# A change to a kernel

A Trainium2 kernel in raw Bass. Each change is traced through the code before it is run; then its result is given, and at the end why.

## The inputs

From the reference program:

~~~python
kernel_name = 'mk_rec_standalone_d1_rec_r8_6bdfae'
_drawn_inputs = setup_inputs
def setup_inputs(seed: int=0):
    np.random.seed(seed)
    _w = jnp.asarray
    def _rec_inputs():
        import jax
        import jax.numpy as jnp
        _rk = jax.random.key(seed)
        r_M = -0.00340659 + 1.00146 * jax.random.normal(jax.random.fold_in(_rk, 1), (512, 512), jnp.float32)
        r_mask = jax.random.bernoulli(jax.random.fold_in(_rk, 2), 0.8999, (1, 512, 6250))
        return (r_M, r_mask)
    r_M, r_mask = _rec_inputs()
    def _L0_rec_setup():
        import jax, jax.numpy as jnp
        import numpy as np
        HEADS = 8
        DIM_HEADS = 64
        LN_EPS = 1e-05
        def layer_norm(x):
            mu = jnp.mean(x, axis=-1, keepdims=True)
            var = jnp.var(x, axis=-1, keepdims=True)
            return (x - mu) / jnp.sqrt(var + LN_EPS)
        key = jax.random.key(seed)
        ks = jax.random.split(key, 12)
        e, n, M_dim, d = (256, 6250, 512, 256)
        inner = HEADS * DIM_HEADS
        s = lambda fan: 1.0 / np.sqrt(fan)
        return {'M': jax.random.normal(ks[0], (e, M_dim), jnp.float32), 'x': jax.random.normal(ks[1], (n, d), jnp.float32), 'mask': jax.random.bernoulli(ks[2], 0.9, (1, e, n)), 'Wq': jax.random.normal(ks[3], (inner, M_dim), jnp.float32) * s(M_dim), 'Wkv': jax.random.normal(ks[4], (2 * inner, d), jnp.float32) * s(d), 'bkv': jax.random.normal(ks[5], (2 * inner,), jnp.float32) * 0.01, 'Wo': jax.random.normal(ks[6], (M_dim, inner), jnp.float32) * s(inner), 'bo': jax.random.normal(ks[7], (M_dim,), jnp.float32) * 0.01, 'W1': jax.random.normal(ks[8], (4 * M_dim, M_dim), jnp.float32) * s(M_dim), 'b1': jax.random.normal(ks[9], (4 * M_dim,), jnp.float32) * 0.01, 'W2': jax.random.normal(ks[10], (M_dim, 4 * M_dim), jnp.float32) * s(4 * M_dim), 'b2': jax.random.normal(ks[11], (M_dim,), jnp.float32) * 0.01}
    _L0_rec_all = _L0_rec_setup()
    _L0_rec_in = {k: v for k, v in _L0_rec_all.items() if k in ('x', 'Wq', 'Wkv', 'bkv', 'Wo', 'bo', 'W1', 'b1', 'W2', 'b2')}
    del _L0_rec_all
    return {'r_M': r_M, 'r_mask': r_mask, 'L0_rec_x': _L0_rec_in['x'], 'L0_rec_Wq': _L0_rec_in['Wq'], 'L0_rec_Wkv': _L0_rec_in['Wkv'], 'L0_rec_bkv': _L0_rec_in['bkv'], 'L0_rec_Wo': _L0_rec_in['Wo'], 'L0_rec_bo': _L0_rec_in['bo'], 'L0_rec_W1': _L0_rec_in['W1'], 'L0_rec_b1': _L0_rec_in['b1'], 'L0_rec_W2': _L0_rec_in['W2'], 'L0_rec_b2': _L0_rec_in['b2']}
def setup_inputs(seed=0):
    import zlib
    import numpy as np
    out = dict(_drawn_inputs(seed))
    spreads = {}
    factors = {'L0_rec_bkv': 5.271, 'L0_rec_bo': 5.614, 'L0_rec_b1': 8.0, 'L0_rec_b2': 6.723}
    for name, (base, spread) in spreads.items():
        noise = np.random.default_rng([zlib.crc32(name.encode()), seed]).standard_normal(out[name].shape)
        drawn = base * np.exp(spread * noise) if base else spread * noise
        out[name] = jnp.asarray(drawn.astype(out[name].dtype))
    for name, factor in factors.items():
        out[name] = (out[name] * factor).astype(out[name].dtype)
    return out
~~~

## The kernel

This version passes the check below. Parts that the changes do not touch are left out, as marked.

~~~python
from contextlib import ExitStack
import concourse.bass as bass
from concourse import mybir
from concourse.alu_op_type import AluOpType as ALU
ACT = mybir.ActivationFunctionType
F32 = mybir.dt.float32
F32R = mybir.dt.float32r
BF16 = mybir.dt.bfloat16
U8 = mybir.dt.uint8
P = 128
E = 512
N = 6250
D = 256
DM = 512
INNER = 512
HEADS = 8
DH = 64
FF = 2048
QT = E // P
PAIRS = HEADS // 2
U = 2 * QT
KT = 7
CHUNK = KT * P
CHUNKS = -(-N // CHUNK)
NPAD = CHUNKS * CHUNK
HALF = CHUNK // 2
TV = 2 * KT
FT = FF // P
DC = D // P
MC = DM // P
KEYS_AT = 3
BIG = 2.0 ** 100
EPS = 1e-5
HALVES = [(half, to) for half in range(2) for to in range(2)]
SCALE = DH ** -0.5
TERMS = ((0, 0), (0, 1), (1, 0))
V_SLOTS = -(-KT // 2)
PRE = 2
ACT_COPIES = (0, 1, 2, 4, 6, 8, 10, 12)
TP_USES = (TV + 1) // 3
BODY = PAIRS * U + V_SLOTS + PAIRS
def chunk_schedule(first, last):
    out = []
    def products(p, start, keys, ahead):
        done = start
        parts = [[] for _ in range(KT)]
        for n, k in enumerate(keys):
            parts[KEYS_AT + n].extend([("K", k, 0), ("H", k, 0)])
            parts[KEYS_AT + n + 1].append(("H", k, 1))
            parts[KEYS_AT + n + (1 if n + 1 < len(keys) else 2)].extend([("L", k, 0), ("L", k, 1)])
        while ahead < 2:
            out.append(("T", p, ahead))
            ahead += 1
        if p + 1 < PAIRS:
            out.append(("E", p + 1, start - 1))
        for k in range(KT):
            while ahead < min(TV, 2 * k + 4):
                out.append(("T", p, ahead))
                ahead += 1
            if p + 1 == PAIRS and last and k % 2 == 0 and k // 2 < p:
                out.extend([("G", k // 2, 0), ("B", k // 2, 0), ("D", k // 2, 0)])
            if k == 1:
                out.append(("Z", p, 0))
                if p == 0 and not last:
                    out.append(("X", 0, 0))
                if p > 0 and last:
                    out.append(("O", 0, p - 1))
            if p + 1 < PAIRS and done < U:
                for n in range(2):
                    if done < U:
                        out.extend([("S", p + 1, done)])
                        if done > start:
                            out.append(("E", p + 1, done - 1))
                        done += 1
                    if k == 0 and n == 0:
                        out.extend([("W", p, 0), ("W", p, 1)])
            elif p + 1 < PAIRS and k == KEYS_AT:
                out.append(("E", p + 1, U - 1))
            out.extend(parts[k])
            if ("W", p, 2 * k) not in out:
                out.extend([("W", p, 2 * k), ("W", p, 2 * k + 1)])
    def output(p):
        return [] if first and p < 0 else [("F", p, 0), ("A", p, 0)] + ([("N", p, 0)] if last and p >= 0 else [])
    for p in range(PAIRS):
        keys = (2, 3) if p == 0 else () if p == 1 or last else (PAIRS + p - 2,)
        copy = [] if first and p <= 1 else [("C", p - 2, 0)]
        if p == 1 and not first:
            out.extend([*copy, ("V", 0, 0), ("S", 1, 0), ("T", 0, 0),
                        ("V", 0, 1), *output(-1), ("S", 1, 1), ("E", 1, 0), ("T", 0, 1),
                        ("V", 0, 2), ("S", 1, 2), ("T", 0, 2), ("V", 0, 3), ("E", 1, 1), ("S", 1, 3), ("E", 1, 2)])
            products(0, 4, keys, 3)
            continue
        if first and p == 0:
            for i in range(U):
                out.extend([("S", 0, i)] + ([("V", 0, i // 2)] if i % 2 == 0 else []) + ([("E", 0, i - 1)] if i else []))
                if i in (1, 3):
                    k = keys[i // 2]
                    out.extend([("K", k, 0), ("H", k, 0), ("H", k, 1)])
                if i in (3, 7):
                    k = keys[i // 4]
                    out.extend([("L", k, 0), ("L", k, 1)])
            out.append(("E", 0, U - 1))
            continue
        out.extend([("S", p, 0), *copy, *output(p - 2), ("S", p, 1)])
        if first and p == 1:
            out.extend([("T", 0, 0), ("T", 0, 1), ("E", 1, 0)])
            products(0, 2, keys, 2)
        else:
            out.extend([("T", p - 1, 0), ("T", p - 1, 1), ("E", p, 0)])
            products(p - 1, 2, keys, 2)
    if last:
        tail = PAIRS - 1
        out.extend([("C", tail - 1, 0), *output(tail - 1)])
        products(tail, U, (), 0)
        out.extend([("C", tail, 0), ("Y", 0, 0), *output(tail), ("Y", 0, 1), ("G", tail, 0), ("B", tail, 0), ("D", tail, 0),
                    ("Y", 0, 2), ("R", 0, 0), ("R", 0, 1), ("R", 0, 2), ("Y", 0, 3), ("R", 0, 3)])
    return out
def build(nc, x, mask, mt, mn, wq, wk, wv, bk, bv, wo, bo, w1, b1, w2, b2, out):
    with ExitStack() as ctx:
        def sb(name, shape, dt, where=ctx):
            return where.enter_context(nc.sbuf_tensor(name, shape, dt))
        def psum(name, shape):
            return ctx.enter_context(nc.psum_tensor(name, shape, F32))
        def sem(name):
            return ctx.enter_context(nc.semaphore(name))
        slot = psum("slot", [P, 2, 2, 512])
        tail = psum("tail", [P, 4, 512])
        tp = tail[:, :3]
        outT = tail[:, 3]
        ident = sb("ident", [P, P], F32)
        q2 = [sb("q2_hi", [P, HEADS, E], F32R), sb("q2_lo", [P, HEADS, E], F32R)]
        acc = sb("acc", [P, PAIRS, QT, P], F32)
# ... lines 133 to 159 left out
        pre = att.enter_context(ExitStack())
        mt_raw = sb("mt_raw", [P, MC, E], F32, pre)
        wq_raw = sb("wq_raw", [P, MC, INNER], F32, pre)
        mt2 = [sb("mt_hi", [P, MC, E], F32R, pre), sb("mt_lo", [P, MC, E], F32R, pre)]
        wq2 = [sb("wq_hi", [P, MC, INNER], F32R, pre), sb("wq_lo", [P, MC, INNER], F32R, pre)]
        wk_raw = sb("wk_raw", [P, DC, INNER], F32, pre)
        wv_raw = sb("wv_raw", [P, DC, INNER], F32, pre)
# ... lines 167 to 170 left out
        m_res = sb("m_res", [P, QT, DM], F32)
        w1_raw = sb("w1_raw", [P, 2, MC, P], F32)
        w2_raw = sb("w2_raw", [P, 2, DM], F32)
        ao2 = [sb("ao_hi", [P, PAIRS, E], F32R), sb("ao_lo", [P, PAIRS, E], F32R)]
        w12 = [sb("w1_hi", [P, 2, MC, P], F32R), sb("w1_lo", [P, 2, MC, P], F32R)]
        w22 = [sb("w2_hi", [P, 2, DM], F32R), sb("w2_lo", [P, 2, DM], F32R)]
        norm = sb("norm", [P, QT, DM], F32)
        stats = sb("stats", [P, QT, 6], F32)
        meanvar = sb("meanvar", [P, QT, 2], F32)
        var_eps = sb("var_eps", [P, QT], F32)
        rstd = sb("rstd", [P, QT], F32)
        shift = sb("shift", [P, QT], F32)
        mT2 = [sb("mT_hi", [P, MC, E], F32R), sb("mT_lo", [P, MC, E], F32R)]
        hid = sb("hid", [P, 2, E], F32)
        hid2 = [sb("hid_hi", [P, 2, E], F32R), sb("hid_lo", [P, 2, E], F32R)]
# ... lines 186 to 212 left out
        proj_done, m_ready, ln_step, mres2 = sem("proj_done"), sem("m_ready"), sem("ln_step"), sem("mres2")
        mT_filled, mThi, mTlo = sem("mT_filled"), sem("mThi_s"), sem("mTlo_s")
        w1hi, w1lo, w2hi, w2lo = sem("w1hi_s"), sem("w1lo_s"), sem("w2hi_s"), sem("w2lo_s")
        hid_filled, hidhi, hid_f32, hidlo = sem("hid_filled"), sem("hidhi_s"), sem("hid_f32"), sem("hidlo_s")
        shift_ready, var_kept = sem("shift_ready"), sem("var_kept")
        var_ready, rstd_ready = sem("var_ready"), sem("rstd_ready")
        down_done, z_ready = sem("down_done"), sem("z_ready")
        def in_register(eng, value):
            return value if isinstance(value, int) else eng.to_reg(value)
        def rows(half):
            return slice(DH * half, DH * half + DH)
        def x_taken(c):
            return c + 2
        def q_bank(p):
            return tail[:, p]
        def early(c, p):
            return isinstance(c, int) and c == 0 and 2 <= p < PAIRS
        def key_banks(c, p, j):
            return tail[:, 2 * p - PAIRS:2 * p - PAIRS + 2, :HALF] if early(c, p) else slot[:, j, :, :HALF]
        def slot_use(c, i):
            g = PRE + i if isinstance(c, int) and c == 0 else i
            return g % 2, c * (BODY // 2) + g // 2
        def slot_plan(c, sched):
            plan, i = {}, 0
            for step in sched:
                if step[0] in "SV" or step[0] == "K" and not early(c, step[1]):
                    plan[step] = i
                    i += 1
            return plan
        def pair_no(c, p):
            return c * PAIRS + p
        def tp_use(n, i):
            return i % 3, n * TP_USES + i // 3
        def chunks(eng, body):
            body(0, chunk_schedule(True, False))
            mid = chunk_schedule(False, False)
            with eng.Fori(1, CHUNKS - 1) as c:
                body(c, mid)
            body(CHUNKS - 1, chunk_schedule(False, True))
        def hidden_tiles(eng, body):
            for j in range(2):
                body(0, j)
            with eng.Fori(2, FT - 3, 2) as i:
                for j in range(2):
                    body(i, j)
            for j in range(2):
                body(FT - 2, j)
        def per_head(stat, p):
            v = stat[:, p, :].rearrange("p (h t) -> p t h", h=2)
            return v.unsqueeze(3).to_broadcast([P, QT, 2, DH])
        def head(p, h):
            start = P * (p % PAIRS) + DH * h
            return slice(start, start + DH)
        def by_tile(bank):
            return bank.rearrange("p (k n) -> p k n", k=MC)
        def gather_bank(p):
            return tp[:, 0] if p == PAIRS - 1 else slot[:, p // 2, p % 2]
        def by_head(t):
            return t.rearrange("p t (h d) -> p t h d", h=2)
        block = ctx.enter_context(nc.Block())
        @block.sync
        def _(sp):
            sp.dma_start(wk_raw[:], wk).then_inc(wk_in, 16)
            for b in range(2):
                cols = slice(b * HALF, b * HALF + HALF)
                sp.dma_start(x_raw[:, :, cols], x[0, :, :, cols]).then_inc(x0_in[b], 16)
            for i in range(2):
                part = slice(i * MC // 2, (i + 1) * MC // 2)
                sp.dma_start(mt_raw[:, part], mt[:, part]).then_inc(mt_in[i], 16)
                sp.dma_start(wq_raw[:, part], wq[:, part]).then_inc(wq_in[i], 16)
            sp.dma_start(bk_sb[:], bk).then_inc(bk_in, 16)
            sp.dma_start(mask_raw[:], mask[0]).then_inc(mask_in, 16)
            sp.dma_start(wv_raw[:], wv).then_inc(wv_in, 16)
            sp.dma_start(bv_sb[:], bv).then_inc(bias_in, 16)
            sp.dma_start(b1_sb[:], b1).then_inc(bias_in, 16)
            sp.dma_start(bo_sb[:], bo.to_broadcast([P, DM])).then_inc(bias_in, 16)
            sp.dma_start(b2_sb[:], b2.to_broadcast([P, DM])).then_inc(bias_in, 16)
            for p in range(PAIRS):
                for part, done in enumerate((qhi_done, qlo_done)):
                    sp.wait_ge(done, p + 1)
                    for half in range(2):
                        sp.dma_start(q2[part][rows(1 - half), 2 * p + half].bitcast(F32),
                                     q2[part][rows(half), 2 * p + half].bitcast(F32)).then_inc(q_placed[p], 16)
            with sp.Fori(1, CHUNKS) as c:
                taken, lowered = in_register(sp, x_taken(c - 1)), in_register(sp, c * QT)
# ... lines 298 to 302 left out
                sp.dma_start(mask_raw[:], mask[bass.ds(c, 1)].rearrange("a p k n -> (a p) k n")).then_inc(mask_in, 16)
            j, before = slot_use(CHUNKS - 1, slot_plan(CHUNKS - 1, chunk_schedule(False, True))[("V", 0, V_SLOTS - 1)])
            sp.wait_ge(filled[j], before + 1)
            sp.wait_ge(lower_ready, CHUNKS * QT)
# ... lines 307 to 317 left out
            for t in range(QT):
                sp.wait_ge(z_ready, t + 1)
                sp.dma_start(out[t], norm[:, t]).then_inc(out_done, 16)
            sp.wait_ge(out_done, 16 * QT)
        @block.gpsimd
        def _(pool):
            nc.gpsimd.memset(ident[:], 0.0).then_inc(zeroed, 1)
            nc.gpsimd.memset(total[:], 0.0)
            nc.gpsimd.memset(minus_half[:], -0.5)
            nc.gpsimd.memset(acc[:], 0.0)
            nc.gpsimd.memset(negmax_old[:], 3e38).then_inc(zeroed, 1)
            pool.wait_ge(zeroed, 2)
            nc.gpsimd.affine_select(out=ident[:], in_=ident[:], compare_op=ALU.not_equal, fill=1.0, base=0,
                                    pattern=[[-1, P]], channel_multiplier=1).then_inc(ident_ready, 1)
            def lower_tile(t):
                nc.gpsimd.tensor_scalar(lower[:, t], mask_raw[:, t], -1.0, -BIG, ALU.add, ALU.mult).then_inc(lower_ready, 1)
# ... lines 334 to 340 left out
            def body(c, sched):
                plan = slot_plan(c, sched)
                if isinstance(c, int) and c == CHUNKS - 1:
                    pool.wait_ge(lower_ready, CHUNKS * QT)
                    nc.gpsimd.memset(lower[:, :, N - c * CHUNK:], 2 * BIG).then_inc(lower_ready, 1)
                for step in sched:
                    kind, p, i = step
                    if kind == "Z":
# ... lines 349 to 358 left out
                        nc.gpsimd.tensor_tensor(total[:, p], total[:, p], psumrow[:, p], ALU.add).then_inc(stats_kept, 1)
                        if not isinstance(n, int) or n >= PAIRS:
                            pool.wait_ge(tp_copied[2], (n - PAIRS + 1) * TP_USES + 1)
                        nc.gpsimd.tensor_tensor(by_head(acc[:, p]), by_head(acc[:, p]), per_head(alpha, p), ALU.mult).then_inc(acc_scaled, 1)
# ... lines 363 to 390 left out
            def hidden_lo(i, j):
                pool.wait_ge(hidhi, i + j + 1)
                nc.gpsimd.tensor_tensor(hid2[1][:, j], hid[:, j], hid2[0][:, j], ALU.subtract).then_inc(hidlo, 1)
            def inv_deviation(t, before):
                pool.wait_ge(var_ready, before + t + 1)
                nc.gpsimd.tensor_scalar(var_eps[:, t:t + 1], meanvar[:, t, 1:2], EPS, None, ALU.add).then_inc(var_kept, 1)
                pool.wait_ge(var_kept, before + t + 1)
                nc.gpsimd.tensor_tensor(rstd[:, t:t + 1], var_eps[:, t:t + 1], minus_half[:], ALU.pow).then_inc(rstd_ready, 1)
                pool.wait_ge(rstd_ready, before + t + 1)
                nc.gpsimd.tensor_scalar(shift[:, t:t + 1], meanvar[:, t, 0:1], rstd[:, t:t + 1], -1.0, ALU.mult, ALU.mult).then_inc(shift_ready, 1)
            for t in range(QT):
                inv_deviation(t, 0)
            for t in range(QT):
                pool.wait_ge(m_ready, t + 1)
                nc.gpsimd.tensor_tensor(m_res[:, t], norm[:, t], b2_sb[:], ALU.add).then_inc(mres2, 1)
            hidden_tiles(pool, hidden_lo)
            for t in range(QT):
                inv_deviation(t, QT)
        @block.scalar
        def _(act):
            def keys_hi(p, banks, half):
                nc.scalar.activation(kst[rows(half), 2 * p + half].rearrange("p (b n) -> p b n", b=2),
                                     banks[rows(half)], ACT.Identity, bias=bk_sb[rows(half), p:p + 1]).then_inc(khi_done, 1)
            act.wait_ge(wk_in, 16)
            nc.scalar.copy(wk2[0][:], wk_raw[:]).then_inc(wk_hi, 1)
            for b in range(2):
                cols = slice(b * HALF, b * HALF + HALF)
                act.wait_ge(x0_in[b], 16)
                nc.scalar.copy(x2[0][:, :, cols], x_raw[:, :, cols]).then_inc(xhi_ready, 1)
            for i in range(2):
                part = slice(i * MC // 2, (i + 1) * MC // 2)
                act.wait_ge(mt_in[i], 16)
                nc.scalar.copy(mt2[0][:, part], mt_raw[:, part]).then_inc(mt_hi, 1)
                act.wait_ge(wq_in[i], 16)
                nc.scalar.copy(wq2[0][:, part], wq_raw[:, part]).then_inc(wq_hi, 1)
            act.wait_ge(bk_in, 16)
            for p in range(2):
# ... lines 428 to 430 left out
            for p in range(PAIRS):
# ... lines 432 to 435 left out
                if p == 0:
                    act.wait_ge(wv_in, 16)
                    nc.scalar.copy(wv2[0][:], wv_raw[:]).then_inc(wv_hi, 1)
            def body(c, sched):
                plan = slot_plan(c, sched)
                for step in sched:
# ... lines 442 to 448 left out
                    if kind == "V":
                        j, before = slot_use(c, plan[step])
                        n = min(2, KT - 2 * i)
                        act.wait_ge(filled[j], before + 1)
                        nc.scalar.copy(val[:, 2 * i:2 * i + n], slot[:, j, :n]).then_inc(drained[j], 1)
                    if kind == "H":
                        j = None
# ... lines 456 to 461 left out
                        keys_hi(p % PAIRS, key_banks(c, p, j), i)
                    if kind == "T" and i in ACT_COPIES:
                        n = pair_no(c, p) * TV + i
                        b, before = tp_use(pair_no(c, p), i)
                        act.wait_ge(tp_filled[b], before + 1)
                        if not isinstance(n, int) or n >= 4:
                            act.wait_ge(pv_done, n - 3)
                        nc.scalar.copy(pT[:, (p * TV + i) % 4], tp[:, b]).then_inc(tp_copied[b], 1)
                    if kind == "C":
                        n = pair_no(c, p)
                        act.wait_ge(pv_done, (n + 1) * TV)
                        if not isinstance(n, int) or n >= 1:
                            act.wait_ge(tp_filled[2], n * TP_USES)
                        nc.scalar.copy(outT_sb[:], outT[:]).then_inc(outT_copied, 1)
                    if kind == "B":
                        act.wait_ge(aoT_filled, p + 1)
                        nc.scalar.activation(ao2[0][:, p], gather_bank(p), ACT.Identity, bias=bv_sb[:, p:p + 1]).then_inc(aohi, 1)
                    if kind == "Z":
                        act.wait_ge(drop_ready, pair_no(c, p) + 1)
                        nc.scalar.activation(alpha[:, p % PAIRS], drop[:, p % PAIRS], ACT.Exp).then_inc(alpha_ready, 1)
            chunks(act, body)
            def up_weights_hi(n, j):
                act.wait_ge(w1_in[j], (n - j) * 8 + 16)
                nc.scalar.copy(w12[0][:, j], w1_raw[:, j]).then_inc(w1hi, 1)
            def down_weights_hi(n, j):
                act.wait_ge(w2_in[j], (n - j) * 8 + 16)
                nc.scalar.copy(w22[0][:, j], w2_raw[:, j]).then_inc(w2hi, 1)
            def layer_scale(t, before, done):
                act.wait_ge(shift_ready, before + t + 1)
                nc.scalar.activation(norm[:, t], norm[:, t], ACT.Identity, scale=rstd[:, t:t + 1], bias=shift[:, t:t + 1]).then_inc(done, 1)
            up_weights_hi(0, 0)
            up_weights_hi(1, 1)
            down_weights_hi(0, 0)
            def transposed_hi(t):
                act.wait_ge(mT_filled, t + 1)
                nc.scalar.copy(mT2[0][:, :, P * t:P * t + P], by_tile(tp[:, t % 2])).then_inc(mThi, 1)
            for t in range(QT):
                layer_scale(t, 0, m_ready)
                if t >= 1:
                    transposed_hi(t - 1)
            transposed_hi(QT - 1)
            def hidden_f32(i, j):
                n = i + j
                act.wait_ge(hid_filled, n + 1)
                if not isinstance(n, int) or n >= 2:
                    act.wait_ge(hidlo, n - 1)
                nc.scalar.activation(hid[:, j], tp[:, j], ACT.Relu, bias=b1_sb[:, bass.ds(n, 1)]).then_inc(hid_f32, 1)
                if not isinstance(n, int) or n + 2 < FT:
                    up_weights_hi(n + 2, j)
                if not isinstance(n, int) or n + 1 < FT:
                    if not isinstance(n, int) or n > 0:
                        act.wait_ge(down_done, n)
                    down_weights_hi(n + 1, 1 - j)
            hidden_tiles(act, hidden_f32)
            for t in range(QT):
                layer_scale(t, QT, z_ready)
        @block.vector
        def _(dve):
            def keys_lo(p, banks, half, done):
                lo = nc.vector.scalar_tensor_tensor(
                    out=kst[rows(1 - half), 2 * p + half].rearrange("p (b n) -> p b n", b=2),
                    in0=banks[rows(half)], scalar=bk_sb[rows(half), p:p + 1],
                    in1=kst[rows(half), 2 * p + half].rearrange("p (b n) -> p b n", b=2), op0=ALU.add, op1=ALU.subtract)
                if half == 1:
                    lo.then_inc(done, 1)
            dve.wait_ge(wk_hi, 1)
            nc.vector.tensor_tensor(wk2[1][:], wk_raw[:], wk2[0][:], ALU.subtract).then_inc(wk_lo, 1)
            for b in range(2):
                cols = slice(b * HALF, b * HALF + HALF)
                dve.wait_ge(xhi_ready, b + 1)
                nc.vector.tensor_tensor(x2[1][:, :, cols], x_raw[:, :, cols], x2[0][:, :, cols], ALU.subtract).then_inc(xlo_ready, 1)
            for i in range(2):
                part = slice(i * MC // 2, (i + 1) * MC // 2)
                dve.wait_ge(mt_hi, i + 1)
                nc.vector.tensor_tensor(mt2[1][:, part], mt_raw[:, part], mt2[0][:, part], ALU.subtract).then_inc(mt_lo, 1)
                dve.wait_ge(wq_hi, i + 1)
                nc.vector.tensor_tensor(wq2[1][:, part], wq_raw[:, part], wq2[0][:, part], ALU.subtract).then_inc(wq_lo, 1)
            dve.wait_ge(bk_in, 16)
            for p in range(2):
# ... lines 541 to 543 left out
            for p in range(PAIRS):
                dve.wait_ge(qhi_done, p + 1)
                for half in range(2):
                    last = nc.vector.scalar_tensor_tensor(out=q2[1][rows(half), 2 * p + half], in0=q_bank(p)[rows(half)],
                                                          scalar=-SCALE, in1=q2[0][rows(half), 2 * p + half],
                                                          op0=ALU.mult, op1=ALU.subtract)
                last.then_inc(qlo_done, 1)
            dve.wait_ge(zeroed, 2)
            def body(c, sched):
                plan = slot_plan(c, sched)
                for step in sched:
                    kind, p, i = step
                    if kind == "S":
                        j, before = slot_use(c, plan[step])
                        t = i % QT
                        final = isinstance(c, int) and c == CHUNKS - 1
                        written = in_register(dve, before + 1)
                        masks = taken = None
                        if p == 0 and (i == 0 if final else i < QT):
                            masks = in_register(dve, CHUNKS * QT + 1 if final else c * QT + t + 1)
                        if i == 0 and (not isinstance(c, int) or c > 0):
                            taken = in_register(dve, 2 * (pair_no(c, p) - PAIRS + 1))
                        dve.wait_ge(zeroed, 2)
# ... lines 567 to 570 left out
                        dve.wait_ge(filled[j], written)
                        nc.vector.tensor_tensor_reduce(
                            out=prob[:, p % 2, i].rearrange("p (b n) -> p b n", b=2),
                            in0=slot[:, j, :, :HALF], in1=lower[:, t].rearrange("p (b n) -> p b n", b=2),
                            scale=1.0, scalar=negmax_old[:, p, i:i + 1], op0=ALU.add, op1=ALU.min,
                            accum_out=negmax[:, p, i:i + 1]).then_inc(drained[j], 1)
                    if kind == "L":
                        j = None if early(c, p) else slot_use(c, plan[("K", p, 0)])[0]
                        dve.wait_ge(khi_done, 2 * (c * PAIRS + p) + 2)
                        keys_lo(p % PAIRS, key_banks(c, p, j), i, early_placed if early(c, p) else drained[j])
                    if kind == "T" and i not in ACT_COPIES:
                        n = pair_no(c, p) * TV + i
                        b, before = tp_use(pair_no(c, p), i)
                        dve.wait_ge(tp_filled[b], before + 1)
                        if not isinstance(n, int) or n >= 4:
                            dve.wait_ge(pv_done, n - 3)
                        nc.vector.tensor_copy(pT[:, (p * TV + i) % 4], tp[:, b]).then_inc(tp_copied[b], 1)
                    if kind == "A":
                        n = pair_no(c, p)
# ... lines 590 to 592 left out
                        own = acc[:, p % PAIRS].rearrange("p t n -> p (t n)")
                        nc.vector.tensor_tensor(own, own, tp[:, b], ALU.add).then_inc(tp_copied[b], 1)
                    if kind == "N":
                        n = pair_no(c, p)
                        b, before = tp_use(n, TV)
                        dve.wait_ge(stats_kept, 2 * (n + 1))
                        nc.vector.reciprocal(inv[:, p], total[:, p]).then_inc(inv_ready, 1)
                        dve.wait_ge(tp_copied[b], before + 1)
                        dve.wait_ge(inv_ready, p + 1)
                        nc.vector.tensor_tensor(by_head(acc[:, p]), by_head(acc[:, p]), per_head(inv, p), ALU.mult).then_inc(norm_ready, 1)
                    if kind == "D":
                        dve.wait_ge(aohi, p + 1)
                        nc.vector.scalar_tensor_tensor(out=ao2[1][:, p], in0=gather_bank(p), scalar=bv_sb[:, p:p + 1], in1=ao2[0][:, p],
                                                       op0=ALU.add, op1=ALU.subtract).then_inc(aolo, 1)
            chunks(dve, body)
            def layer_norm(t, src, count):
                nc.vector.tensor_tensor(norm[:, t], src, m_res[:, t], ALU.add).then_inc(ln_step, 1)
                dve.wait_ge(ln_step, count + 1)
                nc.vector.bn_stats(stats[:, t], norm[:, t]).then_inc(ln_step, 1)
                dve.wait_ge(ln_step, count + 2)
                nc.vector.bn_aggr(meanvar[:, t], stats[:, t]).then_inc(var_ready, 1)
            def up_weights_lo(n, j):
                dve.wait_ge(w1hi, n + 1)
                nc.vector.tensor_tensor(w12[1][:, j], w1_raw[:, j], w12[0][:, j], ALU.subtract).then_inc(w1lo, 1)
            def down_weights_lo(n, j):
                dve.wait_ge(w2hi, n + 1)
                nc.vector.tensor_tensor(w22[1][:, j], w2_raw[:, j], w22[0][:, j], ALU.subtract).then_inc(w2lo, 1)
            up_weights_lo(0, 0)
            up_weights_lo(1, 1)
            down_weights_lo(0, 0)
            def transposed_lo(t):
                dve.wait_ge(mThi, t + 1)
                nc.vector.tensor_tensor(mT2[1][:, :, P * t:P * t + P], by_tile(tp[:, t % 2]), mT2[0][:, :, P * t:P * t + P],
                                        ALU.subtract).then_inc(mTlo, 1)
            dve.wait_ge(mres_ready, 1)
            for t in range(QT):
                dve.wait_ge(proj_done, t + 1)
                layer_norm(t, slot[:, t // 2, t % 2], 2 * t)
                if t >= 2:
                    transposed_lo(t - 2)
            for t in range(QT - 2, QT):
                transposed_lo(t)
            def hidden_hi(i, j):
                n = i + j
                dve.wait_ge(hid_f32, n + 1)
                nc.vector.tensor_copy(hid2[0][:, j], hid[:, j]).then_inc(hidhi, 1)
                if not isinstance(n, int) or n + 2 < FT:
                    up_weights_lo(n + 2, j)
                if not isinstance(n, int) or n + 1 < FT:
                    down_weights_lo(n + 1, 1 - j)
            hidden_tiles(dve, hidden_hi)
            dve.wait_ge(mres2, QT)
            for t in range(QT):
                dve.wait_ge(down_done, FT + t)
                layer_norm(t, slot[:, t // 2, t % 2], 2 * (QT + t))
        @block.tensor
        def _(pe):
            def products(dst, stationary, moving, terms):
                for n, (a, b, k) in enumerate(terms):
                    last = nc.tensor.matmul(dst, stationary(a, k), moving(b, k), start=(n == 0), stop=(n == len(terms) - 1))
                return last
            def split(width):
                return [(a, b, k) for a, b in TERMS for k in range(width)]
            def keys_half(p, banks, b):
                return products(banks[:, b], lambda a, k: wk2[a][:, k, P * p:P * p + P],
                                lambda m, k: x2[m][:, k, b * HALF:b * HALF + HALF], split(DC))
            pe.wait_ge(wk_hi, 1)
            pe.wait_ge(wk_lo, 1)
            for b in range(2):
                pe.wait_ge(xhi_ready, b + 1)
                pe.wait_ge(xlo_ready, b + 1)
# ... lines 664 to 672 left out
            for p in range(PAIRS):
                products(q_bank(p), lambda a, k: wq2[a][:, k, P * p:P * p + P],
                         lambda b, k: mt2[b][:, k], split(MC)).then_inc(q_filled, 1)
            pe.wait_ge(wv_hi, 1)
            pe.wait_ge(wv_lo, 1)
            pe.wait_ge(ident_ready, 1)
            def project(t, start, end):
                terms = [(a, b, k) for k in range(start, end) for a, b in TERMS]
                for n, (a, b, k) in enumerate(terms):
                    last = nc.tensor.matmul(slot[:, t // 2, t % 2], ao2[a][:, k, P * t:P * t + P], wo2[b][:, k],
                                            start=(start == 0 and n == 0), stop=(end == PAIRS and n == len(terms) - 1))
                return last
            def body(c, sched):
                plan = slot_plan(c, sched)
                for step in sched:
# ... lines 688 to 692 left out
                    if kind == "S":
                        h, t = 2 * p + i // QT, i % QT
                        if isinstance(c, int) and c == 0 and i == 0:
                            pe.wait_ge(q_placed[p], 16 * 4)
                        for part in range(2):
                            for b in range(2):
                                last = nc.tensor.matmul(slot[:, j, b, :HALF], q2[part][:, h, P * t:P * t + P],
                                                        kst[:, h, b * HALF:b * HALF + HALF], start=(part == 0), stop=(part == 1))
                        last.then_inc(filled[j], 1)
                    if kind == "V":
                        for n in range(min(2, KT - 2 * i)):
                            kt = 2 * i + n
                            last = products(slot[:, j, n], lambda a, k: x2[a][:, k, P * kt:P * kt + P],
                                            lambda m, k: wv2[m][:, k], split(DC))
                        last.then_inc(filled[j], 1)
                    if kind == "K":
# ... lines 709 to 716 left out
                    if kind == "T":
                        kt, h = i // 2, i % 2
                        if i == 0 and isinstance(c, int) and c == 0 and p == 0:
                            pe.wait_ge(early_placed, 2)
                        if kt == 0:
                            pe.wait_ge(exp_done, pair_no(c, p) * U + QT * (h + 1))
                        b, before = tp_use(pair_no(c, p), i)
                        if not isinstance(before, int) or before > 0:
                            pe.wait_ge(tp_copied[b], before)
                        for t in range(QT):
                            last = nc.tensor.transpose(tp[:, b, P * t:P * t + P],
                                                       prob[:, p % 2, QT * h + t, P * kt:P * kt + P], ident[:])
                        last.then_inc(tp_filled[b], 1)
                    if kind == "W":
                        kt, h = i // 2, i % 2
                        if i == 0:
                            if p == 0:
                                for v in (V_SLOTS - 2, V_SLOTS - 1):
                                    vj, v_before = slot_use(c, plan[("V", 0, v)])
                                    pe.wait_ge(drained[vj], v_before + 1)
                            if not isinstance(c, int) or pair_no(c, p) > 0:
                                pe.wait_ge(outT_copied, pair_no(c, p))
                        b, before = tp_use(pair_no(c, p), i)
                        pe.wait_ge(tp_copied[b], before + 1)
                        nc.tensor.matmul(outT[DH * h:DH * h + DH], val[:, kt, head(p, h)],
                                         pT[:, (p * TV + i) % 4], start=(kt == 0), stop=(kt == KT - 1)).then_inc(pv_done, 1)
                    if kind == "F":
                        n = pair_no(c, p)
                        b, before = tp_use(n, TV)
                        pe.wait_ge(outT_copied, n + 1)
                        pe.wait_ge(tp_copied[b], before)
                        for t in range(QT):
                            last = nc.tensor.transpose(tp[:, b, P * t:P * t + P], outT_sb[:, P * t:P * t + P], ident[:])
                        last.then_inc(tp_filled[b], 1)
                    if kind == "G":
                        pe.wait_ge(norm_ready, p + 1)
                        if p == 0:
                            for unit in (U - 2, U - 1):
                                gj, g_before = slot_use(c, plan[("S", PAIRS - 1, unit)])
                                pe.wait_ge(drained[gj], g_before + 1)
                        for t in range(QT):
                            last = nc.tensor.transpose(gather_bank(p)[:, P * t:P * t + P], acc[:, p, t], ident[:])
                        last.then_inc(aoT_filled, 1)
                    if kind == "Y":
                        if i == 0:
                            pe.wait_ge(wohi, 1)
                            pe.wait_ge(wolo, 1)
                            pe.wait_ge(aolo, PAIRS - 1)
                        project(i, 0, PAIRS - 1)
                    if kind == "R":
                        pe.wait_ge(aolo, PAIRS)
                        project(i, PAIRS - 1, PAIRS).then_inc(proj_done, 1)
            chunks(pe, body)
            for t in range(QT):
                pe.wait_ge(m_ready, t + 1)
                if t >= 2:
                    pe.wait_ge(mTlo, t - 1)
                for k in range(MC):
                    last = nc.tensor.transpose(tp[:, t % 2, P * k:P * k + P], norm[:, t, P * k:P * k + P], ident[:])
                last.then_inc(mT_filled, 1)
            def up(n, j):
                pe.wait_ge(w1lo, n + 1)
                if not isinstance(n, int) or n >= 2:
                    pe.wait_ge(hid_f32, n - 1)
                products(tp[:, j], lambda a, k: w12[a][:, j, k], lambda b, k: mT2[b][:, k], split(MC)).then_inc(hid_filled, 1)
            def down(n, j, first, last_one):
                pe.wait_ge(w2lo, n + 1)
                pe.wait_ge(hidlo, n + 1)
                for t in range(QT):
                    for i, (a, b) in enumerate(TERMS):
                        last = nc.tensor.matmul(slot[:, t // 2, t % 2], hid2[a][:, j, P * t:P * t + P], w22[b][:, j],
                                                start=first and i == 0, stop=last_one and i == len(TERMS) - 1)
                    if last_one or t == QT - 1:
                        last.then_inc(down_done, 1)
            pe.wait_ge(mTlo, QT)
            up(0, 0)
            up(1, 1)
            down(0, 0, True, False)
            with pe.Fori(2, FT - 1, 2) as i:
                up(i, 0)
                down(i - 1, 1, False, False)
                up(i + 1, 1)
                down(i, 0, False, False)
            down(FT - 1, 1, False, True)
def layouts(a):
    import numpy as np
    x = np.zeros((NPAD, D), np.float32)
    x[:N] = a["L0_rec_x"]
    mask = np.zeros((E, NPAD), bool)
    mask[:, :N] = a["r_mask"].reshape(E, N)
    m = a["r_M"]
    wkv = a["L0_rec_Wkv"]
    bkv = a["L0_rec_bkv"]
    def rows(w, k):
        return w.T.reshape(k, P, -1).transpose(1, 0, 2)
    return {
        "x": x.reshape(CHUNKS, CHUNK, DC, P).transpose(0, 3, 2, 1),
        "mask": mask.reshape(QT, P, CHUNKS, CHUNK).transpose(2, 1, 0, 3),
        "mt": rows(m, MC),
        "mn": m.reshape(QT, P, DM).transpose(1, 0, 2),
        "wq": rows(a["L0_rec_Wq"], MC),
        "wk": rows(wkv[:INNER], DC),
        "wv": rows(wkv[INNER:], DC),
        "bk": bkv[:INNER].reshape(PAIRS, P).T,
        "bv": bkv[INNER:].reshape(PAIRS, P).T,
        "wo": rows(a["L0_rec_Wo"], PAIRS),
        "bo": a["L0_rec_bo"].reshape(1, DM),
        "w1": a["L0_rec_W1"].reshape(FT, P, MC, P).transpose(0, 3, 2, 1),
        "b1": a["L0_rec_b1"].reshape(FT, P).T,
        "w2": a["L0_rec_W2"].T.reshape(FT, P, DM),
        "b2": a["L0_rec_b2"].reshape(1, DM),
    }
def kernel(**inputs):
    import numpy as np
    import concourse.bacc as bacc
    from concourse.bass_utils import run_bass_kernel_spmd
    arrays = {f"in_{k}": np.ascontiguousarray(v) for k, v in layouts({k: np.asarray(v) for k, v in inputs.items()}).items()}
    nc = bacc.Bacc("TRN2", target_bir_lowering=False, num_devices=1)
    aps = {k[3:]: nc.dram_tensor(k, v.shape, mybir.dt.from_np(v.dtype), kind="ExternalInput").ap() for k, v in arrays.items()}
    out = nc.dram_tensor("out_z", (QT, P, DM), F32, kind="ExternalOutput").ap()
    build(nc, **aps, out=out)
    r = run_bass_kernel_spmd(nc, [arrays], core_ids=[0])
    return r.results[0]["out_z"].reshape(E, DM)
~~~

## The check

Each version is built for the chip and then run in the instruction-level simulator with its race detector on. The run must end, and the outputs must be finite and agree with the reference within bounds. A version can fail by a data race, a semaphore race, a deadlock, NaN or inf, wrong values, a read of memory that it has not written, or a refusal by the build. The simulator fills memory that was never written with NaN and refuses most reads of bytes that still belong to an earlier tile. The race detector takes semaphore waits and drains, with what follows from them, as order. Queue order serves between TensorE's matmuls and transposes, except in the row-tile case below; on another engine it does not order a compute instruction's write after an earlier compute instruction's read, whatever the distance. It also counts as data races, when nothing orders them, two engines on one PSUM bank and 32-partition quadrant, reads included; two matmuls from different row tiles of one tiling mode into one bank and quadrant; and two Pool instructions in which different Q7 cores both read or both write the same 16 partitions, the cores being counted from each operand's start partition. A wait on an engine's compute instruction covers its earlier compute instructions. Most reads of SBUF or PSUM bytes last written under another tensor's name are refused, padding included.

## Change 1, to the kernel above

~~~diff
--- before.py
+++ after.py
@@ -96,7 +96,7 @@
                 if i in (1, 3):
                     k = keys[i // 2]
                     out.extend([("K", k, 0), ("H", k, 0), ("H", k, 1)])
-                if i in (3, 7):
+                if i in (3, 5):
                     k = keys[i // 4]
                     out.extend([("L", k, 0), ("L", k, 1)])
             out.append(("E", 0, U - 1))
@@ -494,7 +494,7 @@
             down_weights_hi(0, 0)
             def transposed_hi(t):
                 act.wait_ge(mT_filled, t + 1)
-                nc.scalar.copy(mT2[0][:, :, P * t:P * t + P], by_tile(tp[:, t % 2])).then_inc(mThi, 1)
+                nc.scalar.copy(mT2[0][:, :, P * t:P * t + P], by_tile(tp[:, t % 3])).then_inc(mThi, 1)
             for t in range(QT):
                 layer_scale(t, 0, m_ready)
                 if t >= 1:
@@ -622,15 +622,13 @@
             down_weights_lo(0, 0)
             def transposed_lo(t):
                 dve.wait_ge(mThi, t + 1)
-                nc.vector.tensor_tensor(mT2[1][:, :, P * t:P * t + P], by_tile(tp[:, t % 2]), mT2[0][:, :, P * t:P * t + P],
+                nc.vector.tensor_tensor(mT2[1][:, :, P * t:P * t + P], by_tile(tp[:, t % 3]), mT2[0][:, :, P * t:P * t + P],
                                         ALU.subtract).then_inc(mTlo, 1)
             dve.wait_ge(mres_ready, 1)
             for t in range(QT):
                 dve.wait_ge(proj_done, t + 1)
                 layer_norm(t, slot[:, t // 2, t % 2], 2 * t)
-                if t >= 2:
-                    transposed_lo(t - 2)
-            for t in range(QT - 2, QT):
+            for t in range(QT):
                 transposed_lo(t)
             def hidden_hi(i, j):
                 n = i + j
@@ -769,16 +767,28 @@
             chunks(pe, body)
             for t in range(QT):
                 pe.wait_ge(m_ready, t + 1)
-                if t >= 2:
-                    pe.wait_ge(mTlo, t - 1)
+                if t >= 3:
+                    pe.wait_ge(mTlo, t - 2)
                 for k in range(MC):
-                    last = nc.tensor.transpose(tp[:, t % 2, P * k:P * k + P], norm[:, t, P * k:P * k + P], ident[:])
+                    last = nc.tensor.transpose(tp[:, t % 3, P * k:P * k + P], norm[:, t, P * k:P * k + P], ident[:])
                 last.then_inc(mT_filled, 1)
             def up(n, j):
                 pe.wait_ge(w1lo, n + 1)
                 if not isinstance(n, int) or n >= 2:
                     pe.wait_ge(hid_f32, n - 1)
-                products(tp[:, j], lambda a, k: w12[a][:, j, k], lambda b, k: mT2[b][:, k], split(MC)).then_inc(hid_filled, 1)
+                terms = split(MC)
+                if isinstance(n, int) and n == 0:
+                    terms.sort(key=lambda term: term[1])
+                    done = sum(term[1] == 0 for term in terms)
+                    pe.wait_ge(mThi, QT)
+                    for i, (a, b, k) in enumerate(terms[:done]):
+                        nc.tensor.matmul(tp[:, j], w12[a][:, j, k], mT2[b][:, k], start=(i == 0), stop=False)
+                    pe.wait_ge(mTlo, QT)
+                    for i, (a, b, k) in enumerate(terms[done:]):
+                        last = nc.tensor.matmul(tp[:, j], w12[a][:, j, k], mT2[b][:, k], start=False, stop=(i == MC - 1))
+                    last.then_inc(hid_filled, 1)
+                    return
+                products(tp[:, j], lambda a, k: w12[a][:, j, k], lambda b, k: mT2[b][:, k], terms).then_inc(hid_filled, 1)
             def down(n, j, first, last_one):
                 pe.wait_ge(w2lo, n + 1)
                 pe.wait_ge(hidlo, n + 1)
@@ -788,7 +798,6 @@
                                                 start=first and i == 0, stop=last_one and i == len(TERMS) - 1)
                     if last_one or t == QT - 1:
                         last.then_inc(down_done, 1)
-            pe.wait_ge(mTlo, QT)
             up(0, 0)
             up(1, 1)
             down(0, 0, True, False)
~~~

### Trace

1. The hunks in order.
 - Schedule hunk: in the first chunk at p == 0, the second pair of `L` steps moves from i = 7 to i = 5. This touches kst, tail banks 0 to 3, khi_done and early_placed.
 - `transposed_hi`: the ACT read of tp moves from bank `t % 2` to `t % 3`.
 - `transposed_lo`: the DVE read gets the same bank change, and all four calls now follow the four layer_norm calls.
 - PE transposes: they write bank `t % 3`, and the wait becomes mTlo >= t - 2 for t >= 3.
 - `up`: for n == 0 the terms are sorted by moving part, with a wait on mThi >= 4 before the first group and mTlo >= 4 before the second.
 - The standalone `pe.wait_ge(mTlo, QT)` before `up(0, 0)` is removed.

2. Schedule hunk: does `keys[i // 4]` still choose the right pairs? keys = (2, 3). i = 3 gives 3 // 4 = 0, so pair 2; i = 5 gives 5 // 4 = 1, so pair 3. K and H for pair 3 are emitted at i = 3, from keys[3 // 2], ahead of `L` at i = 5. DVE waits on khi_done >= 2*(0 + 3) + 2 = 8, which covers both ACT halves of pair 3, so it does not read tail banks 2 and 3 beside ACT. `L` of pair 2 reads tail banks 0 and 1 after khi_done 6, while ACT is on banks 2 and 3 for pair 3. Those are different banks.

3. Could the earlier `L` hang DVE? It needs only H of pair 3, which precedes i = 5 in the list that ACT walks, and K of pair 3, which PE issues at i = 3. Neither comes after S(0,5). The K, H and E waits are left out. The early form increments early_placed, not drained, so slot counts are unchanged. T(0,0) still waits on `early_placed, 2`. Both `L` pairs have incremented by then, each once, on half 1. This hunk closes.

4. Bank 2 is new to the layer-norm transposes. Who used it last? tp_use(n, TV) gives 14 % 3 = 2, so `F` of the tail pair wrote it and DVE `A` read it. `N` waits on `tp_copied[b], before + 1` and then increments norm_ready; PE `G` for p = 3 waits on norm_ready 4. PE is thus already ordered behind the bank 2 read. Bank 0 was last the gather bank of pair 3, read by `B` and `D`; `R` waits on aolo 4, and `D` itself waited on aohi 4. Bank 1 held T tiles, whose copies the W steps waited for. All three banks are free for t = 0, 1, 2.

5. PE transposes by hand.
 - t = 0: m_ready 1, bank 0.
 - t = 1: m_ready 2, bank 1.
 - t = 2: m_ready 3, bank 2, no mTlo wait.
 - t = 3: m_ready 4, mTlo >= 1, bank 0 again.
 mTlo 1 comes from transposed_lo(0), which itself waited on mThi 1. Both reads of bank 0's first contents are therefore complete, and the reuse at t = 3 is sound.

6. Does delaying every transposed_lo close a cycle? DVE's layer_norm(0..3) need proj_done 1..4, which PE gives in `R` before its transposes, and mres_ready. ACT runs scale 0, scale 1, hi 0, scale 2, hi 1, scale 3, hi 2, hi 3. Each scale needs shift_ready from Pool, which needs var_ready from DVE, and DVE is not held by any transposed_lo during that stretch. hi(0) needs mT_filled 1, available after scale 0. PE at t = 3 needs lo(0), which needs mThi 1. There is no cycle. ln_step counts stay 2t + 1 and 2t + 2, since transposed_lo never touched that semaphore.

7. The `up` arithmetic. split(4) has 12 terms. The stable sort on term[1] puts (0,0,k) and (1,0,k) first, so done = 8. The remaining (0,1,k) are 4, and stop falls at i == MC - 1 = 3. Only the first matmul has start=True, so the group is one accumulation in one bank. The operands are the same F32R tensors as before. The stationary part w12[1][:, 0] is covered by w1lo >= 1, with w12[0] before it through w1hi. Values of mT2[0] are covered by mThi 4, and values of mT2[1] by mTlo 4. The sums are well formed.

8. Now the destination of the first group: does mThi >= 4 also free its bank? `up(0, 0)` writes `tp[:, j]` with j = 0, which is tp[:, 0]. Transpose t = 3 put its output in tp[:, 3 % 3] = tp[:, 0], on all 512 columns. Its readers are ACT hi(3), which makes mThi reach 4, and DVE lo(3):
 `nc.vector.tensor_tensor(mT2[1][:, :, P * t:P * t + P], by_tile(tp[:, t % 3]), ...)`.
 lo(3) waits on mThi >= 4 before it starts, the very value PE waits for. The increment that releases PE's matmul also releases DVE's read, so neither follows the other.

9. Is there some other wait that places lo(3) before the matmul? PE's waits between mT_filled 4 and the first matmul are w1lo >= 1 and mThi >= 4. w1lo 1 comes from up_weights_lo(0, 0), which DVE issues before all layer norms. The latest mTlo seen is 1, at t = 3, covering only lo(0). hid_f32 is not waited on for n = 0. The wait on mTlo 4 inside `up` comes only after eight matmuls have been issued to bank 0. The removed `pe.wait_ge(mTlo, QT)` was the line that held this write behind the read. Nothing printed replaces it, and no part is left out between these lines.

10. Under the former two-bank layout t = 3 sat in bank 1, but here it sits in bank 0, exactly the bank of `up(0, 0)`. The overlap is in the same bytes, in all four quadrants. The Trainium skill's PSUM page says that a TensorE write and a VectorE read on one bank and quadrant at once raise a collision, and that the hardware does not arbitrate. Besides the bank conflict, this is a write after an unordered read: the start=True matmul overwrites the transpose that lo(3) still needs.

11. The remaining places, briefly. `up(1, 1)` writes bank 1, read by lo(1), and comes after mTlo 4 on the PE queue. `down(0, 0)` writes the slot banks, whose layer_norm reads precede lo(0) on DVE, and mTlo 4 covers them. ACT's hidden_f32 of bank 0 waits on hid_filled 1, so it follows the last matmul. These hold.

12. Weighing. The schedule change, the third bank and the split sum are all ordered. The one fault is the first group of `up(0, 0)` writing tp bank 0 while transposed_lo(3) reads it, both released by mThi = 4. It lacks an order on every schedule. Wrong mT_lo values could follow from it, but the unordered pair itself is met first. The forecast is a data race on PSUM bank tp[:, 0].

Verdict before the run: it fails with a data race (chance of passing: 3 in 100).

### Result

The version failed with a data race.

~~~text
PsumBankConflict: PSUM bank conflict (core 0): PE WRITE(tail) and the earlier DVE READ(tail) both use PSUM bank 4, partitions 0-31, and nothing orders them: the earlier instruction is DVE instruction #746 and engine PE is only synchronized with DVE instructions through #743.
Prior Instruction I-2305 : DVE TensorTensor wait:S[mThi_s]>=4 out=[dt.float32r@mT_lo_set+384:[[2048, 128], [512, 4], [1, 128]]] in=[dt.float32@tail_set:[[2048, 128], [1, 512]], dt.float32r@mT_hi_set+384:[[2048, 128], [512, 4], [1, 128]]] op=AluOpType.subtract  update:S[mTlo_s]++1
Current Instruction I-4745 :  PE Matmult wait:S[mThi_s]>=4 out=[dt.float32@tail_set:[[2048, 128], [1, 512]]] in=[dt.float32r@mT_hi_set:[[2048, 128], [1, 512]], dt.float32r@w1_hi_set:[[1024, 128], [1, 128]]] start_tensor_calc=True stop_tensor_calc=False tile_size=(128, 128) tile_position=(0, 0) 
~~~

## Trying a fix

Step 8 found it. PE I-4745, released by mThi_s >= 4, writes bank 4, which is tp[:, 0]. DVE #746 (I-2305) is lo(3), released likewise; PE knows DVE only through #743. Another bank for t = 3, plus mTlo >= 2 for lo(1), keeps the overlap.

~~~diff
--- before.py
+++ after.py
@@ -495,5 +495,5 @@
             def transposed_hi(t):
                 act.wait_ge(mT_filled, t + 1)
-                nc.scalar.copy(mT2[0][:, :, P * t:P * t + P], by_tile(tp[:, t % 3])).then_inc(mThi, 1)
+                nc.scalar.copy(mT2[0][:, :, P * t:P * t + P], by_tile(tp[:, (t + 2) % 3])).then_inc(mThi, 1)
             for t in range(QT):
                 layer_scale(t, 0, m_ready)
@@ -623,5 +623,5 @@
             def transposed_lo(t):
                 dve.wait_ge(mThi, t + 1)
-                nc.vector.tensor_tensor(mT2[1][:, :, P * t:P * t + P], by_tile(tp[:, t % 3]), mT2[0][:, :, P * t:P * t + P],
+                nc.vector.tensor_tensor(mT2[1][:, :, P * t:P * t + P], by_tile(tp[:, (t + 2) % 3]), mT2[0][:, :, P * t:P * t + P],
                                         ALU.subtract).then_inc(mTlo, 1)
             dve.wait_ge(mres_ready, 1)
@@ -771,5 +771,5 @@
                     pe.wait_ge(mTlo, t - 2)
                 for k in range(MC):
-                    last = nc.tensor.transpose(tp[:, t % 3, P * k:P * k + P], norm[:, t, P * k:P * k + P], ident[:])
+                    last = nc.tensor.transpose(tp[:, (t + 2) % 3, P * k:P * k + P], norm[:, t, P * k:P * k + P], ident[:])
                 last.then_inc(mT_filled, 1)
             def up(n, j):
@@ -782,4 +782,5 @@
                     done = sum(term[1] == 0 for term in terms)
                     pe.wait_ge(mThi, QT)
+                    pe.wait_ge(mTlo, 2)
                     for i, (a, b, k) in enumerate(terms[:done]):
                         nc.tensor.matmul(tp[:, j], w12[a][:, j, k], mT2[b][:, k], start=(i == 0), stop=False)
~~~

The tiles now use banks 2, 0, 1, 2. Tile 3 reuses bank 2 after mTlo 1. The first group of up(0, 0) writes bank 0 after hi(1) and lo(1), covered by mThi 4 and mTlo 2, while lo(2) and lo(3) read banks 1 and 2. up(1, 1) follows mTlo 4. The new wait needs only mThi 2 on DVE, so no cycle arises. The changed first uses rest on banks already free; a hidden later fault is the remaining risk. Chance of passing: 93 in 100.

The patched version passed the check.

The pass confirms that the patched version is ordered and gives right values in the simulator; it was not run on a chip, and no hunk was tested alone. The patch cures the fault. It gives up the overlap of the first group with `transposed_lo(1)`, not with `transposed_lo(2)` and `transposed_lo(3)`. "needs only mThi 2 on DVE" leaves out the layer norms and `transposed_lo(0)` ahead of `transposed_lo(1)`, which PE's earlier `mTlo` 1 already covers.

## Why change 1 failed

The rule comes from the message and the PSUM page: two engines must be ordered on one bank and quadrant. The starting kernel was protected by the standalone `pe.wait_ge(mTlo, QT)` before `up(0, 0)`, and its t = 3 used bank 1. A chip would be harmed if the two overlap: the collision is unarbitrated, and the overwrite could spoil `mT_lo`. The failing version was not run on a chip.

The trace in hindsight. The forecast before the failing run was right. Steps 8 and 9 decided it, and they hold. Step 1 is wrong to give the schedule hunk tail banks 0 to 3: the moved `L` steps are those of pair 3 and read only banks 2 and 3, as step 2 has it. The forecast does not rest on this. Step 3 rested partly on left-out K, H and E waits, as it said; the patched version keeps the moved `L` steps, so in the simulator that doubt is settled. The same pass settles there the delayed `transposed_lo` calls of step 6 and the split sum of step 7. Step 4 still serves the patched version: it found all three banks free, so their order of use may change. No second fault was named.

To carry over. When a wait for a second reader is moved behind the first part of a matmul group, check where that group writes as well as what it reads: if the destination bank holds any tile that the second reader may still have to read, the first reader's semaphore alone does not free it.
